# A change to a kernel

A Trainium2 kernel in Tile. Each change is traced through the code before it is run; then its result is given, and at the end why.

## The inputs

The reference program's inputs, by name, type and shape:

~~~text
L0_attn_x: float32 [8, 1024, 256]
L0_attn_W_kv_down: float32 [256, 128]
L0_attn_W_k_up: float32 [128, 256]
L0_attn_W_v_up: float32 [128, 256]
L0_attn_W_q: float32 [256, 256]
L0_attn_W_q_rope: float32 [256, 32]
L0_attn_W_k_rope: float32 [128, 32]
L0_attn_W_o: float32 [256, 256]
L0_ffn_wqkv: float32 [2, 256, 1536]
L0_ffn_q_scale: float32 [2, 64]
L0_ffn_k_scale: float32 [2, 64]
L0_ffn_wo: float32 [2, 512, 256]
L0_ffn_ln_g: float32 [2, 256]
L0_ffn_ln_b: float32 [2, 256]
L0_ffn_w1: float32 [2, 256, 1364]
L0_ffn_b1: float32 [2, 1364]
L0_ffn_w2: float32 [2, 682, 256]
L0_ffn_b2: float32 [2, 256]
~~~

## The kernel

This version passes the check below. Parts that the changes do not touch are left out, as marked.

~~~python
import itertools
import math
from contextlib import ExitStack
import numpy as np
import concourse.bass as bass
import concourse.tile as tile
from concourse import mybir
# ... lines 8 to 13 stand in the diff
PSUM = bass.MemoryType.PSUM
P = 128
D = 256
T = 1024
NT = T // P
EPS = 1e-5
MASKED = 1e30
TOP = 3e38
NH, HD, DR = 16, 16, 32
NPAIR = NH // 2
KD = HD + DR
VW = HD + 1
SCALE = 1.0 / math.sqrt(HD + DR)
QS = -SCALE
LOW, HIGH = 1e-30, 1e10
TURN = 1e17
DEPTH, HEADS, DH, WINDOW = 2, 8, 64, 128
INNER = HEADS * DH
HID = int(D * 4 * 2 / 3)
HCH = [(i, min(P, HID - i)) for i in range(0, HID, P)]
NHC = len(HCH)
CH = 512
NCH = T // CH
class Evacuate:
    def __init__(self, nc, pattern):
        self.nc, self.pattern, self.n = nc, pattern, 0
    def __call__(self, out, in_):
        to = self.pattern[self.n % len(self.pattern)]
        self.n += 1
        if to == "v":
            self.nc.vector.tensor_copy(out, in_)
        else:
            self.nc.scalar.copy(out, in_)
@with_exitstack
# ... lines 48 to 74 left out
):
    nc = tc.nc
    B = x.shape[0]
    const = ctx.enter_context(tc.tile_pool(name="const", bufs=1))
    dram = ctx.enter_context(tc.tile_pool(name="dram", bufs=1, space=bass.MemoryType.DRAM))
    ident = const.tile([P, P], F32, name="ident")
    make_identity(nc, ident)
    half = const.tile([P, 16], F32, name="half")
    nc.gpsimd.memset(half, -0.5)
    x2d = [dram.tile([P, NT, D], F32, tag=f"x2d{b}", name=f"x2d{b}") for b in range(B)]
# ... lines 85 to 88 left out
    def norm_some(xt, n, dst, off, wide, tag, small, psum, evac, b):
# ... lines 90 to 95 left out
        nc.vector.tensor_scalar(ve, mv[:, :, 1], EPS, None, ALU.add)
        rstd = small.tile([P, n], F32, tag="rstd", name=f"rstd{b}")
        rsqrt(rstd, ve, n)
        for g in range(n // 4):
            xn = wide.tile([P, 4, D], F32, tag=tag, name=f"xn{b}_{g}")
            for i in range(4):
                t = 4 * g + i
                nc.vector.tensor_scalar(
                    xn[:, i, :], xt[:, t, :], mv[:, t, 0:1], rstd[:, t : t + 1], ALU.subtract, ALU.mult
                )
            for c in range(2):
                ps = psum.tile([P, 512], F32, tag="mm", name=f"psn{b}_{g}_{c}")
                for i in range(4):
                    nc.tensor.transpose(ps[:, i * P : (i + 1) * P], xn[:, i, c * P : (c + 1) * P], ident)
                evac(dst[:, c, off + g * 512 : off + (g + 1) * 512], ps)
    def mla(ctx: ExitStack, verdict):
        wp = ctx.enter_context(tc.tile_pool(name="w_mla", bufs=1))
        p1 = ctx.enter_context(tc.tile_pool(name="p1", bufs=1))
        even = ctx.enter_context(tc.tile_pool(name="even", bufs=1))
        xp = ctx.enter_context(tc.tile_pool(name="x_mla", bufs=3))
        odd = ctx.enter_context(tc.tile_pool(name="odd", bufs=1))
        late = ctx.enter_context(tc.tile_pool(name="late", bufs=1))
        small = ctx.enter_context(tc.tile_pool(name="small1", bufs=2))
# ... lines 119 to 121 left out
        psum = banks.enter_context(tc.tile_pool(name="psum1", bufs=2, space=PSUM))
        ctx.callback(banks.close)
        shared = None
        def two_banks(name):
            pool = pscore if shared is None else next(shared)
            return pool.tile([P, 2, 512], F32, tag="sc", name=name)
        def bank(name):
            if shared is None:
                return psum.tile([P, 512], F32, tag="mm", name=name)
            return two_banks(name)[:, 0, :]
        of = (even, odd)
        on_v, on_a = Evacuate(nc, "v"), Evacuate(nc, "a")
        HALF = [slice(n * 512, (n + 1) * 512) for n in range(2)]
        def load_x(b):
            xt = xp.tile([P, NT, D], F32, tag="x", name=f"x{b}")
# ... lines 137 to 142 left out
        QUARTER = [slice(32 * n, 32 * n + 32) for n in range(4)]
        def times(out, w, rhs, start, stop):
            for four in QUARTER:
                nc.tensor.matmul(out[four], w[:, four], rhs, start=start, stop=stop)
        def flip(out, t):
            nc.tensor.transpose(out, t, ident)
        first = load_x(0)
        wkvd = wp.tile([P, 2, P], F32, name="wkvd")
        nc.scalar.dma_start(wkvd, W_kv_down.rearrange("(c p) d -> p c d", p=P))
        wqrope = wp.tile([P, 2, DR], F32, name="wqrope")
        wkrope = wp.tile([P, DR], F32, name="wkrope")
        nc.scalar.dma_start(wqrope, W_q_rope.rearrange("(c p) d -> p c d", p=P))
        nc.scalar.dma_start(wkrope, W_k_rope)
        tab = wp.tile([P, 2, T], F32, name="tab")
        nc.scalar.dma_start(tab, rope_tab)
        wqnat = wp.tile([P, 2, D], F32, name="wqnat")
        nc.sync.dma_start(wqnat, W_q.rearrange("(c p) d -> p c d", p=P))
        wknat = wp.tile([P, D], F32, name="wknat")
        nc.sync.dma_start(wknat, W_k_up)
        wv = wp.tile([P, D], F32, name="wv")
        nc.sync.dma_start(wv, W_v_up)
        wout = late.tile([P, 2, D], F32, name="wout")
        for e in range(2):
            for r in range(4):
                lo = 32 * r + HD * e
                nc.sync.dma_start(
                    wout[lo : lo + HD],
                    W_o.rearrange("(m e r p) d -> e r p m d", m=2, e=2, r=4)[e, r],
                )
        wqr = wp.tile([P, 2, P], F32, name="wqr")
        wkr = wp.tile([P, 1, P], F32, name="wkr")
        HR = DR // 2
        for dst, src, plain in ((wqr, wqrope, (1, 1, 0, 0)), (wkr, wkrope.unsqueeze(1), (1, 0, 1, 0))):
            for n, same in enumerate(plain):
# ... lines 177 to 198 stand in the diff
            nc.gpsimd.memset(t[:, :, : NH * VW].rearrange("p t (h d) -> p t h d", d=VW)[..., HD:], 1.0)
            nc.gpsimd.memset(t[:, :, NH * VW :], 1.0)
            vs.append(t)
        ers = [late.tile([P, 1280 + 2048 * c], F32, name=f"er{c}") for c in range(2)]
        most = wp.tile([P, B * 12], F32, name="most")
        least = wp.tile([P, B * 12], F32, name="least")
# ... lines 205 to 211 stand in the diff
                b = self.b
                if part == 0:
                    if n == 0:
                        self.found = []
                    self.mv = small.tile([P, 4, 2], F32, tag="mv", name=f"mv{b}_{n}")
                mv = self.mv
                st = small.tile([P, 2, 6], F32, tag="bnst", name=f"bnst{b}_{n}_{part}")
                for i in range(2):
                    nc.vector.bn_stats(st[:, i], self.x[:, 4 * n + 2 * part + i, :])
                for i in range(2):
                    nc.vector.bn_aggr(mv[:, 2 * part + i, :], st[:, i])
                if part == 0:
                    return
                ve = small.tile([P, 4], F32, tag="ve", name=f"ve{b}_{n}")
                nc.vector.tensor_scalar(ve, mv[:, :, 1], EPS, None, ALU.add)
                rstd = small.tile([P, 4], F32, tag="rstd", name=f"rstd{b}_{n}")
                rsqrt(rstd, ve, 4)
                self.found.append((mv, rstd))
            def normalise(self, n, part):
                mv, rstd = self.found[n]
                if part == 0:
                    if n == 0:
                        self.xn = []
                    self.xn.append(p1.tile([P, 4, D], F32, tag="xn", name=f"xn{self.b}_{n}", bufs=3))
                xn = self.xn[n]
                for i in (2 * part, 2 * part + 1):
                    nc.vector.tensor_scalar(
                        xn[:, i, :], self.x[:, 4 * n + i, :], mv[:, i, 0:1], rstd[:, i : i + 1],
                        ALU.subtract, ALU.mult,
                    )
            def turn(self, n, c):
                if n == c == 0:
                    self.xnT = p1.tile([P, 2, T], F32, tag="xnT", name=f"xnT{self.b}")
                    self.xnc = [self.xnT[:, 0, :], self.xnT[:, 1, :]]
                ps = bank(f"psn{self.b}_{n}_{c}")
                for i in range(4):
                    flip(ps[:, i * P : (i + 1) * P], self.xn[n][:, i, c * P : (c + 1) * P])
                on_a(self.xnT[:, c, HALF[n]], ps)
            def dense(self, name, ws, rhs, n, c, part):
                first, end = c == 0 and not part, c == len(ws) - 1 and part != 0
                if first:
                    self.sums[name, n] = bank(f"{name}{self.b}_{n}")
                ps = self.sums[name, n]
                cols = slice(0, 512) if part is None else slice(256 * part, 256 * part + 256)
                times(ps[:, cols], ws[c], rhs[c][:, HALF[n]][:, cols], first, end)
                return self.sums.pop((name, n)) if end else None
            def down(self, n, c, part=None):
                if n == c == 0 and not part:
                    self.ckvT = p1.tile([P, T], F32, tag="ckvT", name=f"ckvT{self.b}")
                ps = self.dense("psc", [wkvd[:, 0, :], wkvd[:, 1, :]], self.xnc, n, c, part)
                if ps is not None:
                    on_a(self.ckvT[:, HALF[n]], ps)
            def rope_q(self, n, c, part=None):
                if n == c == 0 and not part:
                    self.rq = p1.tile([P, T], F32, tag="rq", name=f"rq{self.b}")
                ps = self.dense("psrq", [wqr[:, 0, :], wqr[:, 1, :]], self.xnc, n, c, part)
                if ps is not None:
                    nc.vector.tensor_tensor(self.rq[:, HALF[n]], ps, tab[:, 0, HALF[n]], ALU.mult)
            def rope_k(self, n, part=None):
                if n == 0 and not part:
                    self.rk = p1.tile([P, T], F32, tag="rk", name=f"rk{self.b}")
# ... lines 273 to 296 stand in the diff
                    self.sums["psv"] = bank(f"psv{self.b}_{g}")
                ps = self.sums["psv"]
                for i in range(2) if part is None else (part,):
                    t = 2 * g + i
                    times(ps[:, i * D : (i + 1) * D], self.ckvT[:, t * P : (t + 1) * P], wv, True, True)
                if part == 0:
                    return
                on_a(
                    self.v[:, 2 * g : 2 * g + 2, : NH * VW].rearrange("p a (h d) -> p a h d", h=NH)[..., :HD],
                    ps.rearrange("p (a h d) -> p a h d", a=2, h=NH),
                )
            def block(self, c, kb):
                q0 = max(c * 512, kb * P)
                w = (c + 1) * 512 - q0
                at = 0
                for i in list(range(4 * c + 1)) + [4 * c + 1, 4 * c + 3, 4 * c + 2]:
                    if i == kb:
                        break
                    at += (c + 1) * 512 - max(c * 512, i * P)
                return q0, w, ers[c][:, at : at + w]
            def rotary(self, c, kb):
                q0, w, er = self.block(c, kb)
                ps = bank(f"psR{self.b}_{c}_{kb}")
                times(ps[:, :w], self.rk[:, kb * P : (kb + 1) * P], self.rq[:, q0 : q0 + w], True, True)
                n = 12 * self.b + 8 * (1 - c) + kb
                nc.scalar.activation(er, ps[:, :w], AF.Exp, scale=SCALE, accum_out=most[:, n : n + 1])
                nc.scalar.activation(ps[:, :w], ps[:, :w], AF.Exp, scale=-SCALE, accum_out=least[:, n : n + 1])
                if q0 == kb * P:
                    nc.gpsimd.affine_select(
                        out=er[:, :P], in_=er[:, :P], pattern=[[1, P]],
                        compare_op=ALU.is_ge, fill=0.0, base=0, channel_multiplier=-1,
                    )
            def start(self):
                b = self.b
                self.rs = small.tile([P, 2, 4, 16], F32, tag="rs", name=f"rs{b}")
                self.acc, self.onat, self.oTs, self.adds = {}, {}, {}, {}
            def scores(self, key, parts):
                two = [two_banks(f"sc{self.b}_{key}_{i}") for i in range(2)]
# ... lines 335 to 346 stand in the diff
                    pt = late.tile([P, 2, 512], F32, tag="pt", name=f"pt{self.b}_{key}_{i}", bufs=6)
                    nc.scalar.activation(pt, sc, AF.Exp, scale=SCALE)
                    pts.append(pt)
                return pts
            def turned(self, parts, pts):
                c, g, kb = parts[0]
                _, w, er = self.block(c, kb)
                if len(parts) == 2 and parts[1][1] == g:
                    er = ers[c][:, sum(512 for i in range(4 * c + 1)) :][:, :512]
                    w = 512
                er = er.unsqueeze(1)
                for pt in pts:
                    t = pt.rearrange("p j (s w) -> p (j s) w", w=w)
                    nc.vector.tensor_tensor(t, t, er.to_broadcast([P, 1024 // w, w]), ALU.mult)
            def values(self, parts, pts):
                lo, ended = 0, []
                for c, g, kb in parts:
                    q0, w, _ = self.block(c, kb)
                    if kb == 0:
                        self.acc[g] = pacc.tile([P, 512], F32, tag=f"acc{g % 2}", name=f"acc{self.b}_{c}_{g}")
                    for n in range(4):
                        h = 4 * g + n
                        nc.tensor.matmul(
                            self.acc[g][32 * n : 32 * n + 32, q0 - c * 512 :],
                            self.v[:, kb, h * VW : h * VW + 32], pts[n // 2][:, n % 2, lo : lo + w],
                            start=(kb == 0), stop=(kb == 4 * c + 3),
                        )
                    lo += w
                    if kb == 4 * c + 3:
                        oT = late.tile([P, 512], F32, tag="oaT", name=f"oaT{self.b}_{c}_{g}", bufs=2)
                        on_a(oT, self.acc.pop(g))
                        ended.append((c, g, oT))
                return ended
            def finished(self, c, g, oT):
                nat = late.tile([P, 16, 32], F32, tag="onat", name=f"onat{self.b}_{c}_{g}", bufs=3)
                nc.vector.transpose(nat.rearrange("p b d -> p (b d)"), oT)
                r = self.rs[:, c, g]
                nc.vector.reciprocal(r, nat[:, :, HD])
                e = g % 2
                if e == 0:
                    self.onat[c, g // 2] = nat
                nc.vector.tensor_tensor(
                    self.onat[c, g // 2][:, :, HD * e : HD * e + HD], nat[:, :, :HD],
                    r.unsqueeze(2).to_broadcast([P, 16, HD]), ALU.mult,
                )
            def turn_back(self, c, g):
                if g % 2:
                    t = late.tile([P, 512], F32, tag="oT", name=f"oT{self.b}_{c}_{g}", bufs=3)
                    nc.vector.transpose(t, self.onat.pop((c, g // 2)).rearrange("p b d -> p (b d)"))
                    self.oTs[c, g // 2] = t
                if (c, g) == (0, 3):
                    verdict(self.rs.rearrange("p c g b -> p (c g b)"), f"a{self.b}")
            def out_add(self, t, i, c=None):
                if i == 0 and not c:
                    self.adds[t] = bank(f"psx{self.b}_{t}").rearrange("p (i d) -> p i d", i=2)
                ps = self.adds[t]
                for n in range(2) if c is None else (c,):
                    col = (t + i) % 4 * P
                    times(ps[:, i], self.oTs[t // 4, n][:, col : col + P], wout[:, n, :], n == 0, n == 1)
                if i == 1 and c != 0:
                    del self.adds[t]
                    two = slice(t, t + 2)
                    nc.vector.tensor_tensor(self.x[:, two, :], ps, self.x[:, two, :], ALU.add)
                    nc.sync.dma_start(x2d[self.b][:, two], self.x[:, two, :])
        beside = {}
        def at(step, who, name, *args):
            beside.setdefault(step, []).append((who, name, args))
        for step, who, *what in (
            (0, -1, "out_add", 6, 1, 1), (0, 0, "query", 1, 1, 0),
            (1, 0, "query", 1, 1, 1),
            (2, 0, "value", 2),
# ... lines 418 to 453 left out
        def do(b, step, only=(-1, 0, 1, 2)):
            for who, name, args in beside.get(step, []):
                if who in only and 0 <= b + who < B:
                    act = getattr(batches[b + who], name)
                    if b == B - 1 and who == 0 and name.startswith("out"):
                        held.append((act, args))
# ... lines 460 to 462 left out
        for c in (1, 0):
            for g in (0, 2):
                k0 = 4 * c
                units += [[(c, i, kb)] for kb in range(k0 + 1) for i in (g, g + 1)]
                units.append([(c, g, k0 + 2), (c, g + 1, k0 + 2)])
# ... lines 468 to 475 left out
        with tc.manual_schedule(engines={E.PE, E.DVE, E.Activation, E.Pool}):
            for b in range(B + 1):
                for step in range(len(units) if b < B else 9):
# ... lines 479 to 482 left out
                    if b < B:
                        if step == 0:
                            batches[b].start()
                        line.append((batches[b], units[step], batches[b].scores(step, units[step])))
# ... lines 487 to 503 left out
                    if done:
                        bt, e = done.pop(0)
                        bt.finished(*e)
                        turning.append((bt, e[:2]))
# ... lines 508 to 511 left out
        verdict.add(ok.rearrange("p m n -> p (m n)"), "turn")
    ST = CH // P
# ... lines 514 to 516 left out
    def local(ctx: ExitStack, verdict):
        wa = ctx.enter_context(tc.tile_pool(name="w_att", bufs=1))
        small = ctx.enter_context(tc.tile_pool(name="small3", bufs=4))
        px = ctx.enter_context(tc.tile_pool(name="l_x", bufs=3))
        pxT = ctx.enter_context(tc.tile_pool(name="l_xT", bufs=2))
        p1 = ctx.enter_context(tc.tile_pool(name="l1", bufs=1))
        p2 = ctx.enter_context(tc.tile_pool(name="l2", bufs=2))
        ppair = [ctx.enter_context(tc.tile_pool(name="pair0", bufs=1, space=PSUM))]
        psum = ctx.enter_context(tc.tile_pool(name="psum3", bufs=3, space=PSUM))
        ppair.append(ctx.enter_context(tc.tile_pool(name="pair1", bufs=1, space=PSUM)))
        pacc = ctx.enter_context(tc.tile_pool(name="pacc3", bufs=1, space=PSUM))
        evac = Evacuate(nc, "a")
        ones = p1.tile([P, 32], F32, name="ones_l")
        nc.gpsimd.memset(ones, 1.0)
        rest_hid = p1.tile([P, CH // 2], F32, name="rest_hid")
        nc.gpsimd.memset(rest_hid, 0.0)
        for lo in (0, 64):
            nc.gpsimd.memset(rest_hid[lo + 32 : lo + 64], 1.0)
        stats = p1.tile([P, 2, B * DEPTH * NT], F32, name="stats")
        xs = [dram.tile([P, NT, D], F32, tag=f"xs{b}", name=f"xs{b}") for b in range(B)]
        ys = [dram.tile([T + 1, D], F32, tag=f"y{i}", name=f"y{i}") for i in range(3)]
# ... lines 538 to 561 left out
        def load_o(l):
            w = wa.tile([P, 4, D], F32, tag="o", name=f"l_o{l}")
# ... lines 564 to 571 left out
        def load_mlp(l):
# ... lines 573 to 575 left out
            w["2"] = wa.tile([P, NF + 1, D], F32, tag="2", name=f"l_2{l}")
# ... lines 577 to 593 left out
            for lo in (0, 64):
                nc.sync.dma_start(w["2"][lo : lo + REST, NF, :], w2[l, FULL:])
                nc.sync.dma_start(w["2"][lo + REST : lo + REST + 1, NF, :], b2[l].rearrange("(o e) -> o e", o=1))
            with nc.allow_non_contiguous_dma(reason="columns of biases, once"):
# ... lines 598 to 609 left out
        def load_x2(b, n):
            xt = p1.tile([P, ST, D], F32, tag="x2", name=f"x2_{b}_{n}")
            nc.sync.dma_start(xt, x2d[b][:, ST * n : ST * n + ST])
            return xt
        def statistics(t, key):
# ... lines 615 to 620 left out
            nc.vector.tensor_scalar(ve, mv[:, :, 1], EPS, None, ALU.add)
# ... lines 622 to 624 left out
        def normalise(t, found):
            mv, rstd = found
            for i in range(ST):
                nc.vector.tensor_scalar(
                    t[:, i, :], t[:, i, :], mv[:, i, 0:1], rstd[:, i : i + 1], ALU.subtract, ALU.mult
                )
        def squares(t, key, z):
            r = t.rearrange("p i (c x d) -> p x i c d", c=2, x=4)
            turned = p1.tile([P, 4, ST, 2, 32], F32, tag="turned", name=f"turned{key}")
# ... lines 634 to 640 left out
        def turn(dst, off, t, key, chunks=range(2)):
            for c in chunks:
                ps = psum.tile([P, CH], F32, tag="mm", name=f"pst{key}_{c}")
                for i in range(ST):
                    nc.tensor.transpose(ps[:, i * P : (i + 1) * P], t[:, i, c * P : (c + 1) * P], ident)
                evac(dst[:, c, off : off + CH], ps)
        def stream(b, l):
            xs_ = px.tile([P, NT, D], F32, tag="xs", name=f"xs{b}_{l}")
            parts = [slice(ST * n, ST * n + ST) for n in range(NCH)]
            for part in parts:
                nc.sync.dma_start(xs_[:, part], (xs if l else x2d)[b][:, part])
# ... lines 652 to 655 left out
            if l == 0:
                normalise(xs_[:, parts[0]], found[0])
                found.append(statistics(xs_[:, parts[1]], f"s{b}_1"))
            yield
            xT = pxT.tile([P, 2, T + 1], F32, tag="xT", name=f"xT{b}_{l}")
            nc.gpsimd.memset(xT[:, 1, 0:1], 0.0)
            for n in range(NCH):
# ... lines 663 to 672 left out
                for i in range(ST):
                    for c in range(2):
                        lo = 1 + n * CH + i * P
                        nc.sync.dma_start(
                            xT[:, c, lo : lo + P].rearrange("p (a t) -> p a t", t=32),
# ... lines 678 to 681 left out
        qkT = p1.tile([P, PLACES + 1, 4, 2, 4, 32], F32, name="qkT")
# ... lines 683 to 689 left out
        class Pass:
# ... lines 691 to 698 left out
            def qk(self, i):
# ... lines 700 to 708 left out
                sq = p1.tile([P, 2, HEADS, DH], F32, tag="sq", name=f"sq{key}")
                nc.scalar.activation(sq, qk, AF.Square)
                t1 = p1.tile([P, 2, HEADS, DH], F32, tag="t1", name=f"t1{key}", bufs=2)
                nc.vector.tensor_tensor(t1, qk, A[:, i].unsqueeze(2).to_broadcast([P, 2, HEADS, DH]), ALU.mult)
                t2 = p1.tile([P, 2, HEADS, DH], F32, tag="t2", name=f"t2{key}")
                for lo, hi in ((0, H), (H, 0)):
                    nc.vector.tensor_tensor(
                        t2[:, :, :, lo : lo + H], qk[:, :, :, hi : hi + H],
                        S[:, i, :, lo : lo + H].unsqueeze(2).to_broadcast([P, 2, HEADS, H]), ALU.mult,
                    )
                nc.gpsimd.tensor_tensor(t1, t1, t2, ALU.add)
                ss = small.tile([P, 2, HEADS], F32, tag="ss", name=f"ss{key}")
                nc.vector.tensor_reduce(ss, sq, AX.X, ALU.add)
# ... lines 722 to 726 left out
            def v(self, i):
# ... lines 728 to 733 left out
                self.vs[i] = p1.tile([P, INNER], F32, tag="v", name=f"v{key}", bufs=6)
                evac(self.vs[i], pv)
            def transposes(self, i):
                key = self.key(i)
                r = self.rot.pop(i).rearrange("p n h d -> p n (h d)").rearrange("p n (c x d) -> p n x c d", c=4, x=4)
                t = p1.tile([P, 4, 4, 2, 32], F32, tag="turned", name=f"turned{key}")
# ... lines 740 to 755 left out
            def scores(self, i):
# ... lines 757 to 760 left out
                for g in range(2):
                    key = f"{self.key(i)}_{g}"
                    flat = next(turns)
                    for c in range(2):
                        for j in range(2):
                            rows = slice(64 * j, 64 * j + DH)
                            for t in range(4):
                                keys = slice(32 * t, 32 * t + 32)
                                q0, q1 = 32 * t, min(32 * t + 32 + P, n * P)
                                nc.tensor.matmul(
                                    flat[keys, 2 * j + c, q0:q1].rearrange("p (b t) -> p b t", t=32),
                                    qkT[rows, at, t, 1, 2 * g + c, :],
                                    q[rows, q0 // 32 : q1 // 32, 0, 2 * g + c, :], start=True, stop=True,
                                )
                    pt = p1.tile([P, 4, 2 * P], F32, tag="pt", name=f"pt{key}", bufs=5)
                    nc.scalar.activation(pt[:, :, : n * P], flat[:, :, : n * P], AF.Exp, scale=-1.0)
# ... lines 777 to 785 left out
                    self.pts[i].append(pt)
            def both(self, i):
                self.sums = [self.pts[i][g][:, :, :P] for g in range(2)]
                if i:
                    for g in range(2):
                        t = p1.tile([P, 4, P], F32, tag="both", name=f"both{self.key(i)}_{g}", bufs=2)
                        nc.vector.tensor_tensor(t, self.sums[g], self.pts[i - 1][g][:, :, P:], ALU.add)
                        self.sums[g] = t
            def values(self, i):
                key, vs, pts, oTs = self.key(i), self.vs, self.pts, self.oTs
                blocks = [(i - 1, P)] if i else []
                blocks.append((i, 0))
# ... lines 798 to 811 left out
                for g in range(2):
                    for j in range(4):
                        nc.tensor.matmul(
                            s[32 * j : 32 * j + 32, g, :], ones, self.sums[g][:, place(j), :], start=True, stop=True
                        )
                rs = p1.tile([P, 2, P], F32, tag="lrs", name=f"rs{key}")
# ... lines 818 to 821 left out
                nc.vector.tensor_reduce(stats[:, 1, at : at + 1], s, AX.XY, ALU.add)
# ... lines 823 to 826 left out
                nc.vector.tensor_reduce(stats[:, 0, at : at + 1], rs, AX.XY, ALU.add)
                if i:
                    del vs[i - 1], pts[i - 1]
            def output(self, n):
                oT = self.oTs.pop(n)
                x_, y, key = self.x_, self.y, f"{self.b}_{self.l}"
                two = slice(2 * n, 2 * n + 2)
                ps = psum.tile([P, 2, D], F32, tag="mm", name=f"psw{key}_{n}")
# ... lines 835 to 840 left out
                nc.vector.tensor_tensor(x_[:, two], ps, x_[:, two], ALU.add)
                rows = slice(2 * n * P, (2 * n + 2) * P)
                nc.sync.dma_start(y[rows, :P].rearrange("(t p) d -> p t d", p=P), x_[:, two, :P])
                rows = slice(2 * n * P + 1, (2 * n + 2) * P + 1)
                nc.sync.dma_start(y[rows, P:].rearrange("(t p) d -> p t d", p=P), x_[:, two, P:])
                m, o = divmod(2 * n + 2, ST)
                if o == 0:
                    self.hs[m - 1] = p2.tile([P, ST, D], F32, tag="h", name=f"h{key}_{m - 1}")
                    rows = slice((m - 1) * CH, m * CH)
                    nc.sync.dma_start(self.hs[m - 1], y[rows].rearrange("(t p) d -> p t d", p=P))
# ... lines 851 to 870 left out
        def scale_chunk(k, w):
            if k in ON_PE:
# ... lines 873 to 875 left out
                for c in range(2):
                    ps = psum.tile([P, CH], F32, tag="mm", name=f"psth{k}_{c}")
                    for i in range(ST):
                        nc.tensor.transpose(ps[:, i * P : (i + 1) * P], t[:, i, c * P : (c + 1) * P], ident)
                    nc.scalar.activation(
                        d[:, c], ps, AF.Identity, scale=w["gain"][:, c : c + 1], bias=w["shift"][:, c : c + 1]
                    )
                ds[k] = d.rearrange("p c (s a t) -> p c s a t", a=4, t=32)
            elif k < len(chunks):
                for c in range(2):
                    nc.scalar.activation(
                        ds[k][:, :, c], ds[k][:, :, c], AF.Identity, scale=w["gain"][:, c : c + 1],
# ... lines 888 to 890 left out
        def mlp():
# ... lines 892 to 899 left out
            for k, (q, n) in enumerate(chunks):
# ... lines 901 to 912 left out
                hid = p1.tile([P, NF, CH], F32, tag="hid", name=f"hid{key}")
                for i in range(NF):
# ... lines 915 to 918 left out
                    nc.vector.scalar_tensor_tensor(
                        hid[:, i, :], a, w["b1"][:, 2 * i : 2 * i + 1], ge, ALU.add, ALU.mult
# ... lines 921 to 926 left out
                last = slice(2 * NF, 2 * NF + 1)
# ... lines 928 to 930 left out
                for g in range(2):
                    cols = slice(CH // 2 * g, CH // 2 * (g + 1))
                    nc.vector.scalar_tensor_tensor(
                        rest_hid[64 * g : 64 * g + REST], both[:REST, cols], w["b1"][:REST, last],
                        ge[:REST, cols], ALU.add, ALU.mult,
# ... lines 936 to 941 left out
                sums = [psum.tile([P, 2, D], F32, tag="mm", name=f"psy{key}_{g}") for g in range(2)]
                for g, ps in enumerate(sums):
                    for t in range(2):
                        cols = slice((2 * g + t) * P, (2 * g + t + 1) * P)
                        for i in range(NF):
                            nc.tensor.matmul(
                                ps[:, t, :], hid[:, i, cols], w["2"][:, i, :], start=(t == i == 0), stop=False
                            )
                for t in range(2):
                    for g, ps in enumerate(sums):
                        rows = slice(64 * g, 64 * g + 64)
                        nc.tensor.matmul(
                            ps[:, t, :], rest_hid[rows, t * P : (t + 1) * P], w["2"][rows, NF, :], start=False,
                            stop=(t == 1),
                        )
                for g, ps in enumerate(sums):
                    part = slice(ST * n + 2 * g, ST * n + 2 * g + 2)
                    nc.vector.tensor_tensor(x_[:, part], ps, x_[:, part], ALU.add)
                    if l + 1 < DEPTH:
                        nc.sync.dma_start(xs[b][:, part], x_[:, part])
                    else:
                        rows = slice(n * CH + 2 * g * P, n * CH + (2 * g + 2) * P)
                        both = xt[:, 2 * g : 2 * g + 2]
                        nc.vector.tensor_tensor(both, x_[:, part], both, ALU.add)
                        nc.sync.dma_start(out[b, rows].rearrange("(t p) d -> p t d", p=P), both)
# ... lines 967 to 982 left out
        for _ in range(3 + 2 * NCH):
# ... lines 984 to 994 left out
        with tc.manual_schedule(engines={E.PE, E.DVE, E.Activation, E.Pool}):
            for step in range(windows + LAG):
# ... lines 997 to 1004 left out
                late = step < windows and n and i == 0 and b == 0
                each(step, "both", 4)
                if not late:
                    each(step, "qk", 0)
                each(step, "transposes", 1)
                if not late:
# ... lines 1011 to 1024 left out
                if late:
# ... lines 1026 to 1034 left out
        ok = p1.tile([P, 2, B * DEPTH * NT], F32, name="okl")
        for m, top in enumerate((HIGH, 1 / LOW)):
            nc.vector.tensor_scalar(ok[:, m, :], stats[:, m, :], top, None, ALU.is_le)
        verdict.add(ok.rearrange("p m n -> p (m n)"), "local")
    def general_mla(ctx: ExitStack):
        wp = ctx.enter_context(tc.tile_pool(name="w_mla", bufs=1))
        xp = ctx.enter_context(tc.tile_pool(name="x_mla", bufs=2))
        p1 = ctx.enter_context(tc.tile_pool(name="p1", bufs=1))
        p2 = ctx.enter_context(tc.tile_pool(name="p2", bufs=2))
        small = ctx.enter_context(tc.tile_pool(name="small1", bufs=4))
        psum = ctx.enter_context(tc.tile_pool(name="psum1", bufs=3, space=PSUM))
        evac = Evacuate(nc, "va")
        def load_x(b):
            xt = xp.tile([P, NT, D], F32, tag="x", name=f"x{b}")
# ... lines 1049 to 1055 left out
        wkvd = wp.tile([P, 2, P], F32, name="wkvd")
        nc.sync.dma_start(wkvd, W_kv_down.rearrange("(c p) d -> p c d", p=P))
        wqa = wp.tile([P, 2, P], F32, name="wqa")
        wqb = wp.tile([P, 2, P], F32, name="wqb")
        wka = wp.tile([P, P], F32, name="wka")
        wkb = wp.tile([P, P], F32, name="wkb")
        wq = wp.tile([P, 2, NPAIR, P], F32, name="wq")
        wk = wp.tile([P, NPAIR, P], F32, name="wk")
        for t in (wqa, wqb, wka, wkb, wq, wk):
            nc.gpsimd.memset(t, 0.0)
        HR = DR // 2
        with nc.allow_non_contiguous_dma(reason="weights, once"):
            for c in range(2):
                rows = slice(c * P, (c + 1) * P)
                for j in range(2):
                    o = j * 64 + HD
                    nc.sync.dma_start(wqa[:, c, o : o + DR], W_q_rope[rows, :])
                    nc.sync.dma_start(wqb[:, c, o : o + HR], W_q_rope[rows, HR:])
                    nc.sync.dma_start(wqb[:, c, o + HR : o + DR], W_q_rope[rows, :HR])
            for j in range(2):
                o = j * 64 + HD
# ... lines 1077 to 1079 left out
            for c in range(2):
                nc.sync.dma_start(
                    wq[:, c].rearrange("p n (j s) -> p (n j) s", j=2)[:, :, :HD],
                    W_q[c * P : (c + 1) * P, :].rearrange("p (h d) -> p h d", d=HD),
                )
            nc.sync.dma_start(
                wk.rearrange("p n (j s) -> p (n j) s", j=2)[:, :, :HD],
                W_k_up.rearrange("p (h d) -> p h d", d=HD),
            )
        cosT = wp.tile([P, T], F32, name="cosT")
        nc.sync.dma_start(cosT, rope_cos)
        sinT = wp.tile([P, T], F32, name="sinT")
        nc.sync.dma_start(sinT, rope_sin)
        wv = wp.tile([P, D], F32, name="wv")
        nc.sync.dma_start(wv, W_v_up)
        wout = wp.tile([P, 2, D], F32, name="wout")
        nc.sync.dma_start(wout, W_o.rearrange("(c p) d -> p c d", p=P))
        mask = wp.tile([P, T], F32, name="mask")
        nc.gpsimd.memset(mask, 0.0)
        nc.gpsimd.affine_select(
            out=mask[:, T - P :], in_=mask[:, T - P :], pattern=[[-1, P]], compare_op=ALU.is_ge,
            fill=MASKED, base=0, channel_multiplier=1,
        )
        def rope(dst, wa, wb, rhs, scale, name):
            k = len(rhs)
            for n in range(2):
                cols = slice(n * 512, (n + 1) * 512)
                parts = []
                for w, tab, s in ((wa, cosT, "a"), (wb, sinT, "b")):
                    ps = psum.tile([P, 512], F32, tag="mm", name=f"ps{name}{s}{n}")
                    for c in range(k):
                        nc.tensor.matmul(ps, w[c], rhs[c][:, cols], start=(c == 0), stop=(c == k - 1))
                    r = p2.tile([P, 512], F32, tag=f"rope{s}", name=f"r{name}{s}{n}", bufs=1)
                    nc.vector.scalar_tensor_tensor(r, ps, scale, tab[:, cols], ALU.mult, ALU.mult)
                    parts.append(r)
                nc.gpsimd.tensor_tensor(dst[:, cols], parts[0], parts[1], ALU.add)
        for b in range(B):
            xnT = p2.tile([P, 2, T], F32, tag="xnT", name=f"xnT{b}")
            norm_transposed(xt, xnT, 0, p2, "xn", small, psum, evac, f"a{b}")
            ckvT = p2.tile([P, T], F32, tag="ckvT", name=f"ckvT{b}")
            for n in range(2):
                cols = slice(n * 512, (n + 1) * 512)
                ps = psum.tile([P, 512], F32, tag="mm", name=f"psc{b}_{n}")
                for c in range(2):
                    nc.tensor.matmul(ps, wkvd[:, c, :], xnT[:, c, cols], start=(c == 0), stop=(c == 1))
                evac(ckvT[:, cols], ps)
            rq = p2.tile([P, T], F32, tag="rq", name=f"rq{b}")
            rope(rq, [wqa[:, 0, :], wqa[:, 1, :]], [wqb[:, 0, :], wqb[:, 1, :]],
                 [xnT[:, 0, :], xnT[:, 1, :]], QS, f"q{b}_")
            rk = p2.tile([P, T], F32, tag="rk", name=f"rk{b}")
            rope(rk, [wka], [wkb], [ckvT], 1.0, f"k{b}_")
            v = p2.tile([P, NT, D], F32, tag="v", name=f"v{b}")
            for g in range(NT // 2):
                ps = psum.tile([P, 512], F32, tag="mm", name=f"psv{b}_{g}")
                for i in range(2):
                    t = 2 * g + i
                    nc.tensor.matmul(
                        ps[:, i * D : (i + 1) * D], ckvT[:, t * P : (t + 1) * P], wv, start=True, stop=True
# ... lines 1138 to 1140 left out
            onat = p1.tile([P, NT, D], F32, tag="onat", name=f"onat{b}")
            for pr in range(NPAIR):
                qp = p2.tile([P, T], F32, tag="qp", name=f"qp{b}_{pr}")
                kp = p2.tile([P, T], F32, tag="kp", name=f"kp{b}_{pr}")
                for n in range(2):
                    cols = slice(n * 512, (n + 1) * 512)
                    ps = psum.tile([P, 512], F32, tag="mm", name=f"psk{b}_{pr}_{n}")
                    nc.tensor.matmul(ps, wk[:, pr, :], ckvT[:, cols], start=True, stop=True)
                    nc.vector.tensor_tensor(kp[:, cols], ps, rk[:, cols], ALU.add)
                    ps = psum.tile([P, 512], F32, tag="mm", name=f"psq{b}_{pr}_{n}")
                    for c in range(2):
                        nc.tensor.matmul(
                            ps, wq[:, c, pr, :], xnT[:, c, cols], start=(c == 0), stop=(c == 1)
                        )
                    nc.vector.scalar_tensor_tensor(qp[:, cols], ps, QS, rq[:, cols], ALU.mult, ALU.add)
                acc = psum.tile([P, NT, 2, HD], F32, tag="acc", name=f"acc{b}_{pr}", bufs=1)
                sums = small.tile([P, NT, 2], F32, tag="sums", name=f"sums{b}_{pr}")
                for qt in range(NT):
                    nk = (qt + 1) * P
                    scs = []
                    for j in range(2):
                        rows = slice(64 * j, 64 * j + KD)
                        sc = psum.tile([P, T], F32, tag="big", name=f"sc{b}_{pr}_{qt}_{j}", bufs=2)
                        for k0 in range(0, nk, 512):
                            k1 = min(nk, k0 + 512)
                            nc.tensor.matmul(
                                sc[:, k0:k1], qp[rows, qt * P : nk], kp[rows, k0:k1], start=True, stop=True
                            )
                        scs.append(sc)
                    for j, sc in enumerate(scs):
                        h = 2 * pr + j
                        key = f"{b}_{h}_{qt}"
                        pt = p2.tile([P, T], F32, tag="p", name=f"p{key}", bufs=3)
                        low = small.tile([P, 1], F32, tag="low", name=f"low{key}")
                        nc.vector.tensor_tensor_reduce(
                            out=pt[:, :nk], in0=sc[:, :nk], in1=mask[:, T - nk :], scale=1.0, scalar=TOP,
                            op0=ALU.add, op1=ALU.min, accum_out=low,
                        )
                        nc.scalar.activation(
                            pt[:, :nk], pt[:, :nk], AF.Exp, bias=low, scale=-1.0,
                            accum_out=sums[:, qt, j : j + 1],
                        )
                        for g0 in range(0, qt + 1, 4):
                            g1 = min(qt + 1, g0 + 4)
                            ps = psum.tile([P, 512], F32, tag="mm", name=f"pst{key}_{g0}")
                            for kb in range(g0, g1):
                                nc.tensor.transpose(
                                    ps[:, (kb - g0) * P : (kb - g0 + 1) * P],
                                    pt[:, kb * P : (kb + 1) * P], ident,
# ... lines 1190 to 1192 left out
                            for kb in range(g0, g1):
                                nc.tensor.matmul(
                                    acc[:, qt, j, :], pT[:, (kb - g0) * P : (kb - g0 + 1) * P],
                                    v[:, kb, h * HD : (h + 1) * HD], start=(kb == 0), stop=(kb == qt),
                                )
                rs = small.tile([P, NT, 2], F32, tag="rs", name=f"rs{b}_{pr}")
                nc.vector.reciprocal(rs, sums)
                nc.vector.tensor_tensor(
                    onat[:, :, pr * 2 * HD : (pr + 1) * 2 * HD].rearrange("p t (j d) -> p t j d", j=2),
                    acc, rs.unsqueeze(3).to_broadcast([P, NT, 2, HD]), ALU.mult,
                )
            for t in range(NT):
                ps = psum.tile([P, 512], F32, tag="mm", name=f"pso{b}_{t}")
                for c in range(2):
                    nc.tensor.transpose(ps[:, c * P : (c + 1) * P], onat[:, t, c * P : (c + 1) * P], ident)
# ... lines 1208 to 1264 left out
    def general_local(ctx: ExitStack):
        p1 = ctx.enter_context(tc.tile_pool(name="f1", bufs=1))
        p2 = ctx.enter_context(tc.tile_pool(name="f2", bufs=2))
        p3 = ctx.enter_context(tc.tile_pool(name="f3", bufs=3))
        small = ctx.enter_context(tc.tile_pool(name="small2", bufs=4))
        psum = ctx.enter_context(tc.tile_pool(name="psum2", bufs=3, space=PSUM))
        evac = Evacuate(nc, "va")
        mask = p1.tile([P, 2, WINDOW], F32, name="mask2")
# ... lines 1273 to 1293 left out
        def window(l, b, w, xT, before):
# ... lines 1295 to 1345 left out
            sums = small.tile([P, HEADS], F32, tag="wsums", name=f"sums{key}")
            for g in range(2):
                sc = psum.tile([P, 4, 2, WINDOW], F32, tag="big", name=f"sc{key}_{g}", bufs=2)
                pt = p2.tile([P, 4, 2, WINDOW], F32, tag="p", name=f"p{key}_{g}")
                for i in range(4):
                    h = 4 * g + i
                    rows = slice(64 * (h % 2), 64 * (h % 2) + DH)
# ... lines 1353 to 1384 left out
        def attention(l, b, xT):
            xA = stream(f"xA{b}_{l}")
            kv = None
            for n in range(NCH):
# ... lines 1389 to 1395 left out
                cols = slice(1 + n * CH, 1 + (n + 1) * CH)
# ... lines 1397 to 1405 left out
        def mlp(l, b, xA):
            xM = stream(f"xM{b}_{l}")
            w = W[l]
            for n in range(NCH):
# ... lines 1410 to 1454 left out
                cols = slice(1 + n * CH, 1 + (n + 1) * CH)
# ... lines 1456 to 1493 left out
    class Verdict:
        def __init__(self):
            self.n = 0
        def add(self, ok, name):
# ... lines 1498 to 1515 left out
    with tc.tile_pool(name="psum_v", bufs=1, space=PSUM) as psum:
        ps = psum.tile([1, 1], F32, name="psbad")
        nc.tensor.matmul(ps, bad, column, start=True, stop=True)
        nc.vector.tensor_copy(count, ps)
    taken = nc.values_load(count[0:1, 0:1], min_val=0, max_val=P)
    with tc.If(taken > 0):
        with ExitStack() as one:
            general_mla(one)
        with ExitStack() as weights:
# ... lines 1525 to 1527 left out
            with tc.tile_pool(name="rawtables", bufs=1) as tmp:
# ... lines 1529 to 1531 left out
def _tables():
# ... lines 1533 to 1546 left out
    scale = base[None, :] ** ((t.astype(np.float64) - T // 2) / (WINDOW // 2))[:, None]
# ... lines 1548 to 1562 left out
def _build(inputs):
# ... lines 1564 to 1566 left out
    for name, a in [(n, inputs[n]) for n in _INS] + list(_tables().items()):
        a = np.ascontiguousarray(a)
        arrays[f"in_{name}_dram"] = a
        args.append(
            nc.dram_tensor(f"in_{name}_dram", a.shape, mybir.dt.from_np(a.dtype), kind="ExternalInput").ap()
        )
    shape = arrays["in_L0_attn_x_dram"].shape
    args.append(nc.dram_tensor("out_0_dram", shape, F32, kind="ExternalOutput").ap())
# ... lines 1575 to 1582 left out
~~~

## The check

Each version is built for the chip and then run in the instruction-level simulator with its race detector on. The run must end, and the outputs must be finite and agree with the reference within bounds. A version can fail by a data race, a semaphore race, a deadlock, NaN or inf, wrong values, a read of memory that it has not written, or a refusal by the build. The simulator fills memory that was never written with NaN and refuses most reads of bytes that still belong to an earlier tile. Tile gives a tile its slot at its first write; tiles of one tag take their slots in the order in which the code first writes them, while other ready work may be reordered; a deadlock over slots is found when the kernel is built.

## Change 1, to the kernel above

~~~diff
--- before.py
+++ after.py
@@ -8,6 +8,7 @@
 from concourse._compat import with_exitstack
 from concourse.masks import make_identity
 F32 = mybir.dt.float32
+F32R = mybir.dt.float32r
 AF = mybir.ActivationFunctionType
 ALU = mybir.AluOpType
 AX = mybir.AxisListType
@@ -177,22 +178,6 @@
                 for a in range(2):
                     lo = (a if same else 1 - a) * HR
                     nc.scalar.copy(dst[:, :, n * DR + a * HR : n * DR + a * HR + HR], src[:, :, lo : lo + HR])
-        wq = wp.tile([P, 2, 2, 4, 2, HD], F32, name="wq")
-        wk = wp.tile([P, 2, 4, 2, HD], F32, name="wk")
-        mask = wp.tile([P, 2], F32, name="mask")
-        for e in range(2):
-            nc.vector.tensor_reduce(
-                mask[:, e : e + 1], ident.rearrange("p (r e d) -> p r e d", e=2, d=HD)[:, :, e, :], AX.XY, ALU.add
-            )
-        for m in range(2):
-            for e in range(2):
-                cols = slice(128 * m + 64 * e, 128 * m + 64 * e + 64)
-                nc.scalar.copy(
-                    wq[:, :, m, :, e, :], wqnat[:, :, cols].rearrange("p c (r d) -> p c r d", d=HD)
-                )
-                nc.scalar.copy(wk[:, m, :, e, :], wknat[:, cols].rearrange("p (r d) -> p r d", d=HD))
-        wq = wq.rearrange("p c m r e d -> p c m (r e d)")
-        wk = wk.rearrange("p m r e d -> p m (r e d)")
         vs = []
         for i in range(2):
             t = of[i].tile([P, NT, NH * VW + 32 - VW], F32, name=f"v{i}")
@@ -205,7 +190,7 @@
         class Batch:
             def __init__(self, b):
                 self.b = b
-                self.sums = {}
+                self.sums, self.q, self.k = {}, {}, {}
             def load(self):
                 self.x = load_x(self.b) if self.b else first
             def statistics(self, n, part):
@@ -273,24 +258,40 @@
                 ps = self.dense("psrk", [wkr[:, 0, :]], [self.ckvT], n, 0, part)
                 if ps is not None:
                     nc.vector.tensor_tensor(self.rk[:, HALF[n]], ps, tab[:, 1, HALF[n]], ALU.mult)
+            def halves(self, ps, name):
+                t = p1.tile([P, 2, 512], F32R, tag="halves", name=f"{name}{self.b}", bufs=2)
+                on_a(t[:, 0], ps)
+                nc.vector.tensor_tensor(t[:, 1], ps, t[:, 0], ALU.subtract)
+                return t.bitcast(F32)
             def query(self, m, n, c, part=None):
-                if m == 0 and n == 1 and c == 0 and not part:
-                    self.q = of[self.b % 2].tile([P, 2, T], F32, tag="q", name=f"q{self.b}")
-                ps = self.dense(f"psq{m}_", [wq[:, 0, m, :], wq[:, 1, m, :]], self.xnc, n, c, part)
-                if ps is not None:
-                    on_a(self.q[:, m, HALF[n]], ps)
+                w = [wqnat[:, i, m * P : (m + 1) * P] for i in range(2)]
+                ps = self.dense(f"psq{m}_", w, self.xnc, n, c, part)
+                if ps is None:
+                    return
+                t = self.halves(ps, f"qh{m}{n}_")
+                for g in (2 * m, 2 * m + 1):
+                    q = of[n].tile([P, 2, 512], F32, tag=f"q{g}", name=f"q{self.b}_{g}_{n}")
+                    for s in range(2):
+                        nc.sync.dma_start(
+                            q.rearrange("(n s p) h f -> n s p h f", n=4, s=2)[:, s],
+                            t[64 * (g % 2) : 64 * (g % 2) + 64].rearrange("(n p) h f -> n p h f", n=4),
+                        )
+                    self.q[g, n] = q.bitcast(F32R)
             def keys(self, m, n, part=None):
-                if n == 0 and not part:
-                    if m == 0:
-                        self.k = []
-                    for e in range(2):
-                        g = 2 * m + e
-                        self.k.append(of[self.b % 2].tile([P, T], F32, tag=f"k{g}", name=f"k{self.b}_{g}"))
-                ps = self.dense(f"psk{m}_", [wk[:, m, :]], [self.ckvT], n, 0, part)
-                for e in range(2) if ps is not None else ():
-                    nc.scalar.activation(
-                        self.k[2 * m + e][:, HALF[n]], ps, AF.Identity, scale=mask[:, e : e + 1]
-                    )
+                ps = self.dense(f"psk{m}_", [wknat[:, m * P : (m + 1) * P]], [self.ckvT], n, 0, part)
+                if ps is None:
+                    return
+                t = self.halves(ps, f"kh{m}{n}_")
+                for g in (2 * m, 2 * m + 1):
+                    k = of[self.b % 2 if (m, n) == (0, 0) else 0].tile(
+                        [P, 512], F32, tag=f"k{g}{n}", name=f"k{self.b}_{g}_{n}"
+                    )
+                    for s in range(2):
+                        nc.sync.dma_start(
+                            k.rearrange("(n s p) f -> n s p f", n=4, s=2)[:, s],
+                            t[64 * (g % 2) : 64 * (g % 2) + 64, s].rearrange("(n p) f -> n p f", n=4),
+                        )
+                    self.k[g, n] = k.bitcast(F32R)
             def value(self, g, part=None):
                 self.v = vs[self.b % 2]
                 if not part:
@@ -335,12 +336,15 @@
                 lo = 0
                 for c, g, kb in parts:
                     q0, w, _ = self.block(c, kb)
-                    for n in range(4):
-                        rows = slice(32 * n, 32 * n + 32)
-                        nc.tensor.matmul(
-                            two[n // 2][:, n % 2, lo : lo + w], self.k[g][rows, kb * P : (kb + 1) * P],
-                            self.q[rows, g // 2, q0 : q0 + w], start=True, stop=True,
-                        )
+                    k = self.k[g, kb // 4][:, kb % 4 * P : (kb % 4 + 1) * P]
+                    q = self.q[g, c][:, :, q0 - c * 512 :]
+                    for h in (1, 0):
+                        for n in range(4):
+                            rows = slice(32 * n, 32 * n + 32)
+                            nc.tensor.matmul(
+                                two[n // 2][:, n % 2, lo : lo + w], k[rows], q[rows, h],
+                                start=(h == 1), stop=(h == 0),
+                            )
                     lo += w
                 pts = []
                 for i, sc in enumerate(two):
~~~

### Trace

1. The diff in order.
- Header: adds the name `F32R`.
- Weights: removes `wq`, `wk`, `mask` from pool `w_mla`, with their `tensor_reduce` and `scalar.copy` work.
- `Batch.__init__`: `self.q` and `self.k` become dictionaries.
- `halves`: new F32R tile `[P, 2, 512]` in `p1`, tag `halves`, bufs=2. It is written by ScalarE, then VectorE.
- `query`: `wqnat` as weights, four tags `q0..q3` in pool `of[n]`, each tile `[P, 2, 512]`, filled by two DMAs.
- `keys`: `wknat` as weights, tags `k{g}{n}` `[P, 512]`, filled by two DMAs each.
- `scores`: eight matmuls per part instead of four, in F32R, two per accumulation group.

2. Removed weights. Does anything else printed read `wq`, `wk` or `mask` inside `mla`? The printed readers were `query` and `keys`, both rewritten. `general_mla` makes its own. `wqnat` and `wknat` are loaded by `nc.sync.dma_start(wqnat, ...)` and `nc.sync.dma_start(wknat, W_k_up)` before any batch work, so the new reads have a writer.

3. Head order. The old layout put column 128m+64e+16r+d at row 32r+16e+d, with g=2m+e, so head 4g+r sat at quadrant r. The new code takes rows `64 * (g % 2)` onward of product m and sends row 16n+p to 32n+16s+p. For g=3, n=2, p=5 the source row is 64+37=101 of m=1, column 229, which is head 14 = 4·3+2. `values` uses `h = 4 * g + n`, so the heads agree.

4. Arithmetic. q holds both of its halves on the h axis, repeated for s=0 and s=1. k holds its high half at s=0 and its low half at s=1. A 32-row contraction at h gives (k_hi + k_lo)·q_h, and the sum over h restores k·q. The intended algebra is right.

5. Accumulation in `scores`. The h=1 pass has `start=True` and the h=0 pass `stop=True`. Does one group's start clear another's bits? The four groups of a part lie in `two[n // 2][:, n % 2]`, four separate banks of 512 fp32. With two parts (kb = 4c+2, say) `lo` moves by w in the same banks, and the second part's start comes only after the first part's h=0 pass ended. The Trainium skill's PSUM page says a start clears bits, not data, so the finished columns keep their values. This closes.

6. Order within `halves`. ScalarE writes `t[:, 0]`; VectorE reads it and `ps`, then writes `t[:, 1]`. One tensor input is in PSUM and the other in SBUF, which is legal for VectorE. Tile records the dependency on `t[:, 0]`. The DMA sources are views of `t` by `bitcast(F32)`. Whether the builder accepts an F32R matmul operand that came through this bitcast and a DMA is not shown by any printed line, and the Trainium skill does not say.

7. Slots of q and k over batches. `q{g}` in `of[n]` now has one slot for all batches. Units take c=1 first, then c=0. `q[g, 1]` is last read in the c=1 units, and `q[g, 0]` in c=0. `k[0,1]` and `k[1,1]` are read only where kb ≥ 4, which is c=1. Only (m, n) = (0, 0) alternates pools. Whether each next-batch write comes after the matching last read depends on `beside`, whose lines 418 to 453 are left out. A deadlock is neither shown nor excluded.

8. DMA patterns. The q destination is `q.rearrange("(n s p) h f -> n s p h f", n=4, s=2)[:, s]`, with dims n step 32 rows count 4, p step 1 row count 16, h, f. The second dim steps whole partitions and cannot merge with the first, since 16·1 is not 32. The Trainium skill's DMA page says such a pattern builds and runs, but takes its partition from dim 0 alone and lands later steps inside that partition's row. Read that way, p=15 goes 15·4096 = 61440 bytes along partitions 0, 32, 64 and 96, and the other rows of `q` are never written. The k destination has the same form. The passing `wout` load instead uses separate DMAs on `wout[lo : lo + HD]`. This is a real fault on silicon; whether the simulator addresses flatly is not shown.

9. Space change, bytes per partition.
- Before: q in two pools 2·8192 = 16384; k four tags in two pools 8·4096 = 32768; `wq` 512·4 = 2048; `wk` 256·4 = 1024; `mask` 8. Sum 52232.
- After: q four tags in each of `even` and `odd`, 8·4096 = 32768. k in `even`: eight tags, 8·2048 = 16384; in `odd`: k00 and k10, 4096, once a batch with odd b exists. `halves` 2·4096 = 8192. Sum 61440.
- Growth 9208. That is not small, so the total is due.

10. Total of the printed tiles live in `mla`.
- const: `ident` 512, `half` 64: 576.
- w_mla: `wkvd` 1024, `wqrope` 256, `wkrope` 128, `tab` 8192, `wqnat` 2048, `wknat` 1024, `wv` 1024, `wqr` 1024, `wkr` 512: 15232, besides `most` and `least`.
- p1: `xn` 3·4096 = 12288, `xnT` 8192, `ckvT`, `rq`, `rk` 12288, `halves` 8192: 40960.
- x_mla: 3·8192 = 24576.
- v: width 272+15 = 287, so 8·287·4 = 9184, twice: 18368.
- late: `wout` 2048, `er0` 5120, `er1` 3328·4 = 13312, `pt` 6·4096 = 24576, `oaT` 4096, `onat` 6144, `oT` 6144: 61440.
- q and k: 32768+20480 = 53248.
Running: 576+15232 = 15808; 56768; 81344; 99712; 161152; 214400.

11. Limit. The Trainium skill's SBUF page gives 224 KiB active less 16 KiB of DMA scratch, about 208 KiB. 214400 is already about 1,500 over, without `small1` (`rs` 2·512 alone is 1024), `most`, `least` and any tile in the left-out lines. With `rs` it is 215424. Can some pools share bytes? `w_mla`, `p1`, `even`, `x_mla`, `odd` and `late` are all entered on the same `ctx` and stay open together, and each tag keeps its own slots. Before the change the same list gives 214400−61440+52232 = 205192, or 206216 with `rs`, below about 208 KiB. So the sum agrees with the passing version and crosses the limit only after the change. What is uncertain is the exact scratch figure.

12. Weighing. Allocation is settled at build, before any DMA runs, so the space overrun would be met first. The F32R operand path, if refused, is also met at build. The partition-stepping DMAs of step 8 come next, and the slot order of step 7 stays open. The forecast is that the build refuses the kernel for lack of SBUF space, by a narrow margin of roughly 2 to 3 KiB.

Verdict before the run: the build refuses it (chance of passing: 21 in 100).

### Result

The version was refused by the build.

~~~text
ValueError: Not enough space for pool "late" with 60 kb per partition, max_allocated=0 in MemoryType.SB. There was 57.0625 kb per partition left
  Pool allocated at kernel.py:118
  line 1584, in kernel: nc, arrays = _build(inputs)
  line 1580, in _build: preln_mla_local_kernel(tc, *args)
~~~

## Trying a fix

Step 11 found this fault: the message's 60 kb is the 61440 bytes that step 10 sums for `late`, and 57.0625 kb is what remained for it. 3008 bytes are missing, before `small1`. One spare slot each of `xn` and `onat` yields 6144. Step 8's DMAs are mended too.

~~~diff
--- before.py
+++ after.py
@@ -218,5 +218,5 @@
                     if n == 0:
                         self.xn = []
-                    self.xn.append(p1.tile([P, 4, D], F32, tag="xn", name=f"xn{self.b}_{n}", bufs=3))
+                    self.xn.append(p1.tile([P, 4, D], F32, tag="xn", name=f"xn{self.b}_{n}", bufs=2))
                 xn = self.xn[n]
                 for i in (2 * part, 2 * part + 1):
@@ -272,9 +272,7 @@
                 for g in (2 * m, 2 * m + 1):
                     q = of[n].tile([P, 2, 512], F32, tag=f"q{g}", name=f"q{self.b}_{g}_{n}")
-                    for s in range(2):
-                        nc.sync.dma_start(
-                            q.rearrange("(n s p) h f -> n s p h f", n=4, s=2)[:, s],
-                            t[64 * (g % 2) : 64 * (g % 2) + 64].rearrange("(n p) h f -> n p h f", n=4),
-                        )
+                    for lo in range(0, P, HD):
+                        src = 64 * (g % 2) + lo // 32 * HD
+                        nc.sync.dma_start(q[lo : lo + HD], t[src : src + HD])
                     self.q[g, n] = q.bitcast(F32R)
             def keys(self, m, n, part=None):
@@ -287,9 +285,7 @@
                         [P, 512], F32, tag=f"k{g}{n}", name=f"k{self.b}_{g}_{n}"
                     )
-                    for s in range(2):
-                        nc.sync.dma_start(
-                            k.rearrange("(n s p) f -> n s p f", n=4, s=2)[:, s],
-                            t[64 * (g % 2) : 64 * (g % 2) + 64, s].rearrange("(n p) f -> n p f", n=4),
-                        )
+                    for lo in range(0, P, HD):
+                        src = 64 * (g % 2) + lo // 32 * HD
+                        nc.sync.dma_start(k[lo : lo + HD], t[src : src + HD, lo // HD % 2])
                     self.k[g, n] = k.bitcast(F32R)
             def value(self, g, part=None):
@@ -383,5 +379,5 @@
                 return ended
             def finished(self, c, g, oT):
-                nat = late.tile([P, 16, 32], F32, tag="onat", name=f"onat{self.b}_{c}_{g}", bufs=3)
+                nat = late.tile([P, 16, 32], F32, tag="onat", name=f"onat{self.b}_{c}_{g}", bufs=2)
                 nc.vector.transpose(nat.rearrange("p b d -> p (b d)"), oT)
                 r = self.rs[:, c, g]
~~~

The patch frees 4096 bytes in `p1` and 2048 in `late`: 61.0625 kb against 58 kb leaves 3136 bytes, and the printed tiles of `small1` take about 1344. Two slots hold one batch's `xn` pair and one `onat` pair, likely turned before the next. The DMAs now step partitions only in dim 0. The slot order of `q`, `k` and `halves` rests on left-out lines and remains the main risk. Chance of passing: 57 in 100.

The patched version passed the check.

The run confirms that the two slots cured the shortage and that `q`, `k` and `halves` meet no deadlock; the patched version was not run on a chip. That the pairs are "likely turned before the next" was a guess at left-out lines, borne out for this check. One slot each of `xn` and `onat` is given up. No run kept the old DMAs together with the two slots, so the check does not prove that the split was needed.

## Why change 1 failed

Every pool must fit in what the pools already open leave, a rule that the message itself applies. Before the change the same list was 9208 bytes smaller, so `late` fitted with about 6200 bytes to spare. Neither slot would do alone: `xn` leaves 1088 bytes, while `rs`, `mv` and `bnst` need at least 1184, and `onat` leaves `late` still 0.9375 KiB short.

On a chip. The build refuses this version, so no program exists and nothing reaches a chip.

The trace in hindsight. Steps 9 to 11 decided it, and the sums 9208 and 214400 recount correctly. Step 12's margin of "roughly 2 to 3 KiB" fits the 3008 bytes that `late` lacks, but not the whole shortage, since `rs` behind it needs another 1024.

Step 8 is false in "the other rows of `q` are never written". That holds for s=0, but the `[:, s]` slice with s=1 starts at partitions 16, 48, 80 and 112, so those are written too on that reading. Its partition-stepping pattern never ran; the patched version replaces it by 16-row DMAs such as `q[lo : lo + HD]`.

The patched version keeps the F32R bitcast operands, which settles step 6's doubt for the build and the simulator. Step 7 rested on left-out lines. The patched version still has one slot per q tile and met no deadlock.

To carry over. When a change adds tiles, tags or slots, or enlarges a tile, sum every pool open at once per partition, in bytes, and compare the total with the usable SBUF. A saving must be enough for the pools opened afterwards as well.
